# A change to a kernel

A Trainium2 kernel in raw Bass. Each change is traced through the code before it is run; then its result is given, and at the end why.

## The inputs

From the reference program:

~~~python
kernel_name = 'mk_dlrm_tower_d1_rec_r8_107fd1'
~~~

The reference program's inputs, by name, type and shape:

~~~text
dense_ctx: float32 [2048, 16]
ids: int32 [2048, 39]
tbl_0: float32 [125000, 64]
tbl_1: float32 [1250, 64]
tbl_2: float32 [1000, 64]
tbl_3: float32 [1000, 64]
tbl_4: float32 [1000, 64]
tbl_5: float32 [1000, 64]
tbl_6: float32 [1250, 64]
tbl_7: float32 [1250, 64]
tbl_8: float32 [1250, 64]
tbl_9: float32 [1000, 64]
tbl_10: float32 [1000, 64]
tbl_11: float32 [1250, 64]
tbl_12: float32 [1000, 64]
tbl_13: float32 [125000, 64]
tbl_14: float32 [12500, 64]
tbl_15: float32 [1250, 64]
tbl_16: float32 [1250, 64]
tbl_17: float32 [12500, 64]
tbl_18: float32 [125000, 64]
tbl_19: float32 [1000, 64]
tbl_20: float32 [1250, 64]
tbl_21: float32 [1000, 64]
tbl_22: float32 [12500, 64]
tbl_23: float32 [12500, 64]
tbl_24: float32 [1250, 64]
tbl_25: float32 [1250, 64]
tbl_26: float32 [1000, 64]
tbl_27: float32 [1250, 64]
tbl_28: float32 [1250, 64]
tbl_29: float32 [1250, 64]
tbl_30: float32 [1250, 64]
tbl_31: float32 [1250, 64]
tbl_32: float32 [12500, 64]
tbl_33: float32 [1250, 64]
tbl_34: float32 [1000, 64]
tbl_35: float32 [1250, 64]
tbl_36: float32 [1000, 64]
tbl_37: float32 [12500, 64]
tbl_38: float32 [12500, 64]
W_top1: float32 [144, 512]
b_top1: float32 [512]
W_top2: float32 [512, 256]
b_top2: float32 [256]
W_top3: float32 [256, 1]
L0_rec_inner_w: float32 [128, 39]
~~~

## The kernel

This version passes the check below.

~~~python
from contextlib import ExitStack
import concourse.bass as bass
import numpy as np
from concourse import mybir
F32 = mybir.dt.float32
BF16 = mybir.dt.bfloat16
F16 = mybir.dt.float16
F32R = mybir.dt.float32r
I32 = mybir.dt.int32
ALU = mybir.AluOpType
ACT = mybir.ActivationFunctionType
AX = mybir.AxisListType
P = 128
B, F, E, U = 2048, 39, 64, 128
D, H1, H2 = 16, 512, 256
TB = 128
NB = 2 * TB
STEPS = B // NB
KP = 125
PAIR_CH = [8] * 6 + [10]
PAIRS = len(PAIR_CH)
N_ONEHOT = 2 * PAIRS
MAX_CH = max(PAIR_CH)
PARTS = 3
J = 3
EG = 22
PITCH = J * EG
KT = J * F
UNITS = EG // 2
ORDER = [(g // 2, g % 2, j) for g in range(EG) for j in range(J) if g + EG * j < E]
QUADS = len(ORDER) // 4
FIRST_OF_UNIT = [min(n for n, o in enumerate(ORDER) if o[0] == u) for u in range(UNITS)] + [E]
XR = 4
SQ = 3
OHR = 3
STAGES = 4
HALVES = (slice(0, 4), slice(4, N_ONEHOT))
JOBS = [
    ("look", (0, 0), -0.9), ("look", (0, 1), -0.8), ("mlp", 0, 3), ("look", (1, 0), 3.5),
    ("look", (1, 1), 4.5), ("mlp", 1, 6.5), ("look", (2, 0), 7), ("look", (2, 1), 7),
    ("mlp", 2, 9.5), ("look", (3, 0), 10), ("look", (3, 1), 10.5), ("mlp", 3, 11.5),
    ("look", (4, 0), 12), ("look", (4, 1), 12.5), ("look", (5, 0), 13.5), ("look", (5, 1), 13.5),
    ("look", (6, 0), 15.5), ("look", (6, 1), 17),
]
assert len(JOBS) % 2 == 0
START = -4
TURN_AT = [-1.2, -1.2] + [2 * u - 4.3 for u in range(2, UNITS)]
TURN_LAG = 0.2
HIGH_LAG = -0.1
LOW_LAG = 0.5
QUAD_AT = [2 * ORDER[4 * q + 3][0] + ORDER[4 * q + 3][1] for q in range(QUADS)]
SQUARE_LAG = 0.1
ADD_LAG = 0.6
JOB_LAG = 0.4
FILL_LAG = 0.6
READ_LAG = -0.2
HOT_LEAD = 2.7
HOT_AT = [at - HOT_LEAD for kind, what, at in JOBS if kind == "look" and what[1] == 0]
CAST_AT = max(HOT_AT) + 1
def mlp_jobs(s):
    for n, (kind, part, at) in enumerate(JOBS):
        if kind == "mlp":
            yield n, max(at, EG - 0.6) if part >= 2 and isinstance(s, int) and s == STEPS - 1 else at
def last_in_ring(n, ring, slot):
    return max(m for m in range(n) if m % ring == slot)
def timetable(rows, s):
    steps = [(at + k * EG, k, name, n) for k in (-1, 0, 1) for at, name, n in rows(s + k)
             if START <= at + k * EG < START + EG]
    return [step[1:] for step in sorted(steps, key=lambda step: step[0])]
LOOKS = 2 * PAIRS
MLP_READS = [2, 4, 6, 7]
MLPS = MLP_READS[-1]
def build(nc, tables, ids, ids_by_field, dense_t, w_t, w1, b1, w2, b2, w3, out):
    with ExitStack() as ctx:
        def sb(name, shape, dt):
            return ctx.enter_context(nc.sbuf_tensor(name, shape, dt))
        def pb(name, shape, dt):
            return ctx.enter_context(nc.psum_tensor(name, shape, dt))
        def sem(name):
            return ctx.enter_context(nc.semaphore(name))
        x_all = sb("x_all", [P, 4, F * PITCH], F32)
        x = [x_all[:, k, :] for k in range(4)]
        x_slots = [t.rearrange("p (f c) -> p f c", c=PITCH) for t in x]
        stage = [x_all[0:KP, 2:4, :].rearrange("p k c -> p (k c)")[:, k * 2 * MAX_CH * E:][:, 0:2 * ch * E]
                 .rearrange("p (q c e) -> p q c e", q=2, c=ch)
                 for k, ch in [(n % STAGES, ch) for n, ch in enumerate(PAIR_CH)]]
        idx = [sb(f"idx{k}", [P, F], I32) for k in range(4)]
        idb = sb("idb", [KP, N_ONEHOT, NB], I32)
        idh = sb("idh", [KP, N_ONEHOT, NB], F16)
        onehot = [sb(f"onehot{k}", [KP, MAX_CH, 2, NB], BF16) for k in range(OHR)]
        table = [sb(f"table{k}", [KP, 2, ch, PARTS, E], BF16) for k, ch in enumerate(PAIR_CH)]
        row_no = {ch: sb(f"row_no{ch}", [KP, ch], F32) for ch in sorted(set(PAIR_CH))}
        xh = sb("xh", [KT, XR, 2, NB], F32R)
        xl = sb("xl", [KT, XR, 2, NB], F32R)
        wj = [sb(f"wj{j}", [KT, U], F32) for j in range(J)]
        wjh = [sb(f"wjh{j}", [KT, U], F32R) for j in range(J)]
        wjl = [sb(f"wjl{j}", [KT, U], F32R) for j in range(J)]
        ident = sb("ident", [P, P], F32)
        ones = sb("ones", [P, P], F32)
        sq = [sb(f"sq{k}", [P, 4 * NB], F32) for k in range(SQ)]
        acc_all = sb("acc_all", [P, 2, 4 * NB], F32)
        acc = [acc_all[:, k, :] for k in range(2)]
        z = [sb(f"z{k}", [P, NB], F32) for k in range(2)]
        dense = sb("dense", [P, B], F32R)
        dense_f = acc_all[0:D, :, :].rearrange("p k c -> p (k c)")
        y = [sb(f"y{k}", [1, NB], F32) for k in range(2)]
        w1z = sb("w1z", [P, H1], F32)
        w1d = sb("w1d", [P, H1], F32R)
        w2s = sb("w2s", [P, H1 // P, H2], F32)
        w3s = sb("w3s", [P, H2 // P], F32)
        b1s = sb("b1s", [P, H1 // P], F32)
        b2s = sb("b2s", [P, H2 // P], F32)
        h1 = sb("h1", [P, H1 // P, NB], F32)
        w1d_f = h1[0:D, 0:2, :].rearrange("p k c -> p (k c)")
        h2 = sb("h2", [P, H2 // P, NB], F32)
        delta = [pb(f"delta{k}", [P, 4 * NB], F32) for k in range(2)]
        turned = [pb(f"turned{k}", [P, 2, 2, TB], F32) for k in range(2)]
        side = [pb(f"side{k}", [P, 512], F32) for k in range(2)]
        idx_in = [sem(f"idx_in{k}") for k in range(4)]
        gathered = [sem(f"gathered{k}") for k in range(4)]
        idb_in = [sem(f"idb_in{half}") for half in range(2)]
        tables_in = [sem(f"tables_in{k}") for k in range(PAIRS)]
        wj_in = sem("wj_in")
        mlp_in = sem("mlp_in")
        rest_in = sem("rest_in")
        stored = [sem(f"stored{k}") for k in range(2)]
        pads_zero = sem("pads_zero")
        ones_set = sem("ones_set")
        wj_zero = sem("wj_zero")
        dense_zero = sem("dense_zero")
        ident_set = sem("ident_set")
        rows_set = sem("rows_set")
        part1 = sem("part1")
        rest1 = sem("rest1")
        part2 = sem("part2")
        split = sem("split")
        cast = sem("cast")
        hot = sem("hot")
        looked = sem("looked")
        filled = sem("filled")
        turned_up = sem("turned_up")
        xh_ready = sem("xh_ready")
        xl_ready = sem("xl_ready")
        dense_high = sem("dense_high")
        dense_low = sem("dense_low")
        wj_high = sem("wj_high")
        wj_low = sem("wj_low")
        projected = sem("projected")
        squared = sem("squared")
        summed = sem("summed")
        z_ready = sem("z_ready")
        mlp_done = sem("mlp_done")
        mlp_read = sem("mlp_read")
        out_row = out.rearrange("b o -> o b")
        at_units = lambda s: s * UNITS
        at_quads = lambda s: s * QUADS
        at_sums = lambda s: s * (QUADS - 1)
        at_looks = lambda s: (s + 1) * LOOKS
        at_pairs = lambda s: (s + 1) * PAIRS
        at_mlps = lambda s: (s - 1) * 4
        at_reads = lambda s: (s - 1) * MLPS
        def in_range(s, first=0, last=STEPS - 1):
            return not isinstance(s, int) or first <= s <= last
        def wait(eng, semaphore, value):
            if not isinstance(value, int) or value > 0:
                eng.wait_ge(semaphore, value)
        def supersteps(eng, step, first, last):
            assert (last - first) % 2 == 1
            with eng.Fori(0, (last - first + 1) // 2) as i:
                for k in range(2):
                    step(i * 2 + (first + k), (first + k) % 2)
        with nc.Block() as block:
            @block.sync
            def _(sp):
                def load_idx(s, k):
                    sp.dma_start(idx[k][:, :], ids[bass.ds((s * 2 + k % 2) * TB, TB), :]).then_inc(idx_in[k], 16)
                def load_idb(s):
                    for half, fields in enumerate(HALVES):
                        src = ids_by_field[fields, bass.ds(s * NB, NB)]
                        sp.dma_start(idb[:, fields, :], src.partition_broadcast(KP)).then_inc(idb_in[half], 16)
                load_idx(0, 0)
                load_idx(0, 1)
                load_idb(0)
                for k, ch in enumerate(PAIR_CH):
                    if k >= STAGES:
                        sp.wait_ge(split, k - STAGES + 1)
                    for q in range(2):
                        sp.dma_start(stage[k][:, q, :, :], tables[2 * k + q].rearrange("(p c) e -> p c e", c=ch)).then_inc(tables_in[k], 16)
                    if k == STAGES - 1:
                        sp.dma_start(dense_f[:, :], dense_t).then_inc(mlp_in, 16)
                        sp.dma_start(w1d_f[:, :], w1[P:P + D, :]).then_inc(mlp_in, 16)
                        sp.wait_ge(wj_zero, J)
                        for j in range(J):
                            sp.dma_start(wj[j][j:KT:J, :], w_t).then_inc(wj_in, 16)
                load_idx(1, 2)
                load_idx(1, 3)
                sp.wait_ge(cast, 2)
                load_idb(1)
                sp.dma_start(w1z[:, :], w1[0:P, :]).then_inc(rest_in, 16)
                sp.dma_start(w2s[:, :, :], w2.rearrange("(k p) n -> p k n", p=P)).then_inc(rest_in, 16)
                with nc.allow_non_contiguous_dma(reason="small vectors, once"):
                    sp.dma_start(w3s[:, :], w3.rearrange("(k p) o -> p (k o)", p=P)).then_inc(rest_in, 16)
                    sp.dma_start(b1s[:, :], b1.rearrange("(k p) -> p k", p=P)).then_inc(stored[0], 16)
                    sp.dma_start(b2s[:, :], b2.rearrange("(k p) -> p k", p=P)).then_inc(stored[1], 16)
                def step(s, p):
                    for k in (2 * p, 2 * p + 1):
                        sp.wait_ge(gathered[k], (s - p) * (8 * (F - N_ONEHOT)))
                        load_idx(s, k)
                    sp.wait_ge(cast, s * 2)
                    load_idb(s)
                supersteps(sp, step, 2, STEPS - 1)
                sp.wait_ge(cast, STEPS * 2)
                load_idb(STEPS - 1)
                for k in range(2):
                    sp.wait_ge(stored[k], 16 + 16 * (STEPS // 2))
            @block.gpsimd
            def _(pool):
                def gather(s, p, first=False):
                    if not first:
                        pool.wait_ge(turned_up, at_units(s - 1))
                    for k in (2 * p, 2 * p + 1):
                        pool.wait_ge(idx_in[k], 16 if first else s * 8 + (16 - 8 * p))
                        if not first:
                            pool.nop(nofuse=True)
                        for f in range(N_ONEHOT, F):
                            pool.indirect_dma_start(
                                x_slots[k][:, f, 0:E], None, tables[f],
                                bass.IndirectOffsetOnAxis(idx[k][:, f:f + 1], 0),
                            ).then_inc(gathered[k], 16)
                for ch, rows in row_no.items():
                    pool.iota(rows[:, :], [[1, ch]], base=0, channel_multiplier=ch,
                              allow_small_or_imprecise_dtypes=True).then_inc(rows_set, 1)
                pool.wait_ge(ones_set, 1)
                pool.affine_select(ident[:, :], ones[:, :], [[-1, P]], ALU.is_equal, 0.0,
                                   base=0, channel_multiplier=1).then_inc(ident_set, 1)
                gather(0, 0, first=True)
                pool.wait_ge(split, PAIRS)
                gather(1, 1, first=True)
                supersteps(pool, gather, 2, STEPS - 1)
            @block.tensor
            def _(pe):
                def free_bank(s, n):
                    known = isinstance(s, int)
                    for back in range(3):
                        for m in reversed(range(n if back == 0 else len(JOBS))):
                            kind, what = JOBS[m][:2]
                            there = not known or (s - back >= 1 if kind == "mlp" else -1 <= s - back < STEPS - 1)
                            if m % 2 == n % 2 and there:
                                if kind == "look":
                                    pe.wait_ge(filled, at_looks(s - back) + 2 * what[0] + what[1] + 1)
                                else:
                                    pe.wait_ge(mlp_read, at_reads(s - back) + MLP_READS[what])
                                return
                def look_up(s, n, k, h):
                    free_bank(s, n)
                    if h == 0:
                        pe.wait_ge(hot, at_pairs(s) + k + 1)
                    if isinstance(s, int) and s == -1 and h == 0:
                        pe.wait_ge(split, k + 1)
                    for q in range(2):
                        for c in range(PAIR_CH[k]):
                            mm = pe.matmul(side[n % 2][:, q * PARTS * E:(q + 1) * PARTS * E],
                                           onehot[k % OHR][:, c, q, h * TB:(h + 1) * TB],
                                           table[k][:, q, c, :, :].rearrange("p r e -> p (r e)"),
                                           start=c == 0, stop=c == PAIR_CH[k] - 1)
                    mm.then_inc(looked, 1)
                def mlp(s, n, part, p):
                    if part == 0:
                        pe.wait_ge(z_ready, s)
                    free_bank(s, n)
                    bank = side[n % 2]
                    if part < 2:
                        for m in range(2):
                            cols = slice((2 * part + m) * P, (2 * part + m + 1) * P)
                            o = bank[:, m * NB:(m + 1) * NB]
                            pe.matmul(o, w1z[:, cols], z[1 - p][:, :], start=True, stop=False)
                            mm = pe.matmul(o, w1d[:, cols], dense[:, bass.ds((s - 1) * NB, NB)],
                                           start=False, stop=True)
                    elif part == 2:
                        for m in range(2):
                            for k in range(H1 // P):
                                if m == 0:
                                    pe.wait_ge(mlp_read, at_reads(s) + k + 1)
                                mm = pe.matmul(bank[:, m * NB:(m + 1) * NB], w2s[:, k, m * P:(m + 1) * P],
                                               h1[:, k, :], start=k == 0, stop=k == H1 // P - 1)
                    else:
                        for k in range(H2 // P):
                            pe.wait_ge(mlp_read, at_reads(s) + MLP_READS[1] + k + 1)
                            mm = pe.matmul(bank[0:1, 0:NB], w3s[:, k:k + 1], h2[:, k, :],
                                           start=k == 0, stop=k == H2 // P - 1)
                    mm.then_inc(mlp_done, 1)
                def transpose(s, u, p):
                    if u == 0:
                        for k in (2 * p, 2 * p + 1):
                            pe.wait_ge(gathered[k], (s - p + 2) * (8 * (F - N_ONEHOT)))
                        pe.wait_ge(filled, at_looks(s))
                    wait(pe, xl_ready, at_units(s) + (u - 1 if u >= 2 else 0))
                    for g in range(2):
                        for h in range(2):
                            e0 = 2 * u + g
                            mm = pe.transpose(turned[u % 2][0:KT, g, h, :], x[2 * p + h][:, e0:e0 + EG * (KT - 1) + 1:EG],
                                              ident[:, :])
                    mm.then_inc(turned_up, 1)
                def project(s, group):
                    u, g = group // 2, group % 2
                    if g == 0:
                        pe.wait_ge(xl_ready, at_units(s) + u + 1)
                    for n in range(len(ORDER)):
                        if ORDER[n][:2] != (u, g):
                            continue
                        j = ORDER[n][2]
                        quad = n // 4
                        if n % 4 == 0:
                            wait(pe, squared, at_quads(s) + quad - 1)
                        o = delta[quad % 2][:, (n % 4) * NB:(n % 4 + 1) * NB]
                        pe.matmul(o, wjh[j][:, :], xh[:, u % XR, g, :], start=True, stop=False)
                        pe.matmul(o, wjh[j][:, :], xl[:, u % XR, g, :], start=False, stop=False)
                        mm = pe.matmul(o, wjl[j][:, :], xh[:, u % XR, g, :], start=False, stop=True)
                        if n % 4 == 3:
                            mm.then_inc(projected, 1)
                def rows(s):
                    todo = []
                    if in_range(s):
                        todo += [(TURN_AT[u] + TURN_LAG, "transpose", u) for u in range(UNITS)]
                        todo += [(g, "project", g) for g in range(EG)]
                    if in_range(s, last=STEPS - 2):
                        todo += [(at + JOB_LAG, "look up", n) for n, (kind, _, at) in enumerate(JOBS) if kind == "look"]
                    if in_range(s, first=1, last=STEPS):
                        todo += [(at + JOB_LAG, "mlp", n) for n, at in mlp_jobs(s)]
                    return todo
                def step(s, p):
                    for k, name, n in timetable(rows, s):
                        if name == "transpose":
                            transpose(s + k, n, (p + k) % 2)
                        elif name == "project":
                            project(s + k, n)
                        elif name == "look up":
                            look_up(s + k, n, *JOBS[n][1])
                        else:
                            mlp(s + k, n, JOBS[n][1], (p + k) % 2)
                pe.wait_ge(ident_set, 1)
                for n, (kind, what, _) in enumerate(JOBS):
                    if kind == "look":
                        look_up(-1, n, *what)
                pe.wait_ge(pads_zero, 2)
                pe.wait_ge(wj_low, J)
                step(-1, 1)
                step(0, 0)
                pe.wait_ge(pads_zero, 4)
                pe.wait_ge(dense_low, 4)
                pe.wait_ge(rest_in, 16 * 3)
                supersteps(pe, step, 1, STEPS - 2)
                step(STEPS - 1, 1)
                step(STEPS, 0)
            @block.scalar
            def _(act):
                def cast_ids(s, half):
                    fields = HALVES[half]
                    act.wait_ge(idb_in[half], s * 16 + 16)
                    if half == 0:
                        wait(act, hot, at_pairs(s - 1))
                    act.activation(idh[:, fields, :], idb[:, fields, :], ACT.Copy).then_inc(cast, 1)
                def free_xr(s, u):
                    last = u - XR if u >= XR else last_in_ring(UNITS, XR, u % XR)
                    wait(act, projected, at_quads(s if u >= XR else s - 1) + (FIRST_OF_UNIT[last + 1] - 1) // 4 + 1)
                def high_half(s, u):
                    act.wait_ge(turned_up, at_units(s) + u + 1)
                    free_xr(s, u)
                    act.activation(xh[:, u % XR, :, :], turned[u % 2][0:KT, :, :, :].rearrange("p g h b -> p g (h b)"),
                                   ACT.Copy).then_inc(xh_ready, 1)
                def square(s, quad, p):
                    act.wait_ge(projected, at_quads(s) + quad + 1)
                    if quad == 0:
                        to = acc[p]
                    else:
                        wait(act, summed, at_sums(s) + quad - 1 - (SQ - 1))
                        to = sq[(quad - 1) % SQ]
                    act.activation(to[:, :], delta[quad % 2][:, :], ACT.Square).then_inc(squared, 1)
                def read_mlp(s, n, part, p):
                    act.wait_ge(mlp_done, at_mlps(s) + part + 1)
                    bank = side[n % 2]
                    if part < 3:
                        to, bias = ((h1, b1s), (h1, b1s), (h2, b2s))[part]
                        for m in range(2):
                            k = 2 * part + m if part < 2 else m
                            act.activation(to[:, k, :], bank[:, m * NB:(m + 1) * NB], ACT.Relu,
                                           bias=bias[:, k:k + 1]).then_inc(mlp_read, 1)
                    else:
                        act.wait_ge(stored[1 - p], s * 8 + 8 * p)
                        act.activation(y[1 - p][:, :], bank[0:1, 0:NB], ACT.Copy).then_inc(mlp_read, 1)
                        act.wait_ge(mlp_read, at_reads(s) + MLPS)
                        act.dma_start(out_row[:, bass.ds((s - 1) * NB, NB)], y[1 - p][:, :]).then_inc(stored[1 - p], 16)
                def rows(s):
                    todo = []
                    if in_range(s):
                        todo += [(TURN_AT[u] + HIGH_LAG, "high half", u) for u in range(UNITS)]
                        todo += [(QUAD_AT[q] + SQUARE_LAG, "square", q) for q in range(QUADS)]
                    if in_range(s, first=1, last=STEPS):
                        todo += [(at + JOB_LAG + READ_LAG, "read mlp", n) for n, at in mlp_jobs(s)]
                    if in_range(s, last=STEPS - 2):
                        todo += [(CAST_AT + 0.1 * half, "cast ids", half) for half in range(2)]
                    return todo
                def step(s, p):
                    for k, name, n in timetable(rows, s):
                        if name == "high half":
                            high_half(s + k, n)
                        elif name == "square":
                            square(s + k, n, (p + k) % 2)
                        elif name == "read mlp":
                            read_mlp(s + k, n, JOBS[n][1], (p + k) % 2)
                        else:
                            cast_ids(s + k + 2, n)
                cast_ids(0, 0)
                cast_ids(0, 1)
                for k in range(PAIRS + 1):
                    if k < PAIRS:
                        act.wait_ge(tables_in[k], 32)
                        act.activation(table[k][:, :, :, 0, :], stage[k], ACT.Copy).then_inc(part1, 1)
                    if k:
                        act.wait_ge(rest1, k)
                        act.activation(table[k - 1][:, :, :, 1, :], stage[k - 1], ACT.Copy).then_inc(part2, 1)
                    if k == STAGES - 1:
                        act.wait_ge(wj_in, 16 * J)
                        for j in range(J):
                            act.activation(wjh[j][:, :], wj[j][:, :], ACT.Copy).then_inc(wj_high, 1)
                        act.wait_ge(mlp_in, 32)
                        act.wait_ge(dense_zero, 2)
                        act.activation(dense[0:D, :], dense_f[:, :], ACT.Copy).then_inc(dense_high, 1)
                        act.activation(dense[64:64 + D, :], dense_f[:, :], ACT.Copy).then_inc(dense_high, 1)
                        act.activation(w1d[0:D, :], w1d_f[:, :], ACT.Copy).then_inc(dense_high, 1)
                        act.activation(w1d[32:32 + D, :], w1d_f[:, :], ACT.Copy).then_inc(dense_high, 1)
                act.wait_ge(dense_low, 2)
                act.activation(dense[96:96 + D, :], dense[32:32 + D, :].bitcast(F32), ACT.Copy).then_inc(dense_low, 1)
                act.activation(w1d[96:96 + D, :], w1d[64:64 + D, :].bitcast(F32), ACT.Copy).then_inc(dense_low, 1)
                cast_ids(1, 0)
                cast_ids(1, 1)
                step(-1, 1)
                step(0, 0)
                for k in range(2):
                    act.wait_ge(stored[k], 16)
                supersteps(act, step, 1, STEPS - 2)
                step(STEPS - 1, 1)
                step(STEPS, 0)
            @block.vector
            def _(dve):
                def make_hot(s, k):
                    dve.wait_ge(cast, (s + 1) * 2 + (1 if 2 * k + 2 <= HALVES[0].stop else 2))
                    if k >= OHR:
                        dve.wait_ge(looked, at_looks(s) + 2 * (k - OHR) + 2)
                    elif not (isinstance(s, int) and s == -1):
                        dve.wait_ge(looked, at_looks(s - 1) + 2 * last_in_ring(PAIRS, OHR, k) + 2)
                    ch = PAIR_CH[k]
                    for c in range(ch):
                        ins = dve.tensor_scalar(onehot[k % OHR][:, c, :, :], idh[:, 2 * k:2 * k + 2, :],
                                                row_no[ch][:, c:c + 1], None, ALU.is_equal)
                    ins.then_inc(hot, 1)
                def low_half(s, u):
                    dve.wait_ge(xh_ready, at_units(s) + u + 1)
                    dve.tensor_tensor(xl[:, u % XR, :, :], turned[u % 2][0:KT, :, :, :].rearrange("p g h b -> p g (h b)"),
                                      xh[:, u % XR, :, :].bitcast(F32), ALU.subtract).then_inc(xl_ready, 1)
                def fill(s, n, k, h, p):
                    dve.wait_ge(looked, at_looks(s) + 2 * k + h + 1)
                    parts = side[n % 2][:, 0:2 * PARTS * E].rearrange("p (q r e) -> p q e r", q=2, r=PARTS)
                    dve.tensor_reduce(x_slots[2 * p + h][:, 2 * k:2 * k + 2, 0:E], parts, AX.X, ALU.add).then_inc(filled, 1)
                def add(s, quad, p):
                    if quad == 0:
                        return
                    dve.wait_ge(squared, at_quads(s) + quad + 1)
                    if quad > 1:
                        dve.wait_ge(summed, at_sums(s) + quad - 1)
                    dve.tensor_tensor(acc[p][:, :], acc[p][:, :], sq[(quad - 1) % SQ][:, :], ALU.add).then_inc(summed, 1)
                    if quad == QUADS - 1:
                        dve.wait_ge(summed, at_sums(s) + quad)
                        dve.tensor_reduce(z[p][:, :], acc[p][:, :].rearrange("p (e b) -> p b e", e=4), AX.X,
                                          ALU.add).then_inc(z_ready, 1)
                def rows(s):
                    todo = []
                    if in_range(s):
                        todo += [(TURN_AT[u] + LOW_LAG, "low half", u) for u in range(UNITS)]
                        todo += [(QUAD_AT[q] + ADD_LAG, "add", q) for q in range(QUADS)]
                    if in_range(s, last=STEPS - 2):
                        todo += [(at + FILL_LAG, "fill", n) for n, (kind, _, at) in enumerate(JOBS) if kind == "look"]
                        todo += [(HOT_AT[k], "make hot", k) for k in range(PAIRS)]
                    return todo
                def step(s, p):
                    for k, name, n in timetable(rows, s):
                        if name == "low half":
                            low_half(s + k, n)
                        elif name == "add":
                            add(s + k, n, (p + k) % 2)
                        elif name == "fill":
                            fill(s + k, n, *JOBS[n][1], (p + k + 1) % 2)
                        else:
                            make_hot(s + k, n)
                dve.memset(ones[:, :], 1.0).then_inc(ones_set, 1)
                for j in range(J):
                    dve.memset(wj[j][:, :], 0.0).then_inc(wj_zero, 1)
                for t in x_slots[0:2]:
                    dve.memset(t[:, :, E:PITCH], 0.0).then_inc(pads_zero, 1)
                dve.memset(w1d[:, :].bitcast(F32), 0.0).then_inc(dense_zero, 1)
                dve.memset(dense[:, :].bitcast(F32), 0.0).then_inc(dense_zero, 1)
                dve.wait_ge(rows_set, len(row_no))
                make_hot(-1, 0)
                make_hot(-1, 1)
                def fill_first(pair):
                    for n, (kind, what, _) in enumerate(JOBS):
                        if kind == "look" and what[0] == pair:
                            fill(-1, n, *what, 0)
                for k in range(PAIRS + 1):
                    if k < PAIRS:
                        dve.wait_ge(part1, k + 1)
                        dve.tensor_tensor(stage[k], stage[k], table[k][:, :, :, 0, :], ALU.subtract).then_inc(rest1, 1)
                    if k:
                        dve.wait_ge(part2, k)
                        dve.tensor_tensor(table[k - 1][:, :, :, 2, :], stage[k - 1], table[k - 1][:, :, :, 1, :],
                                          ALU.subtract).then_inc(split, 1)
                    if k == PAIRS - 2:
                        dve.wait_ge(wj_high, J)
                        for j in range(J):
                            dve.tensor_tensor(wjl[j][:, :], wj[j][:, :], wjh[j][:, :].bitcast(F32), ALU.subtract).then_inc(wj_low, 1)
                        dve.wait_ge(dense_high, 4)
                        dve.tensor_tensor(dense[32:32 + D, :], dense_f[:, :], dense[0:D, :].bitcast(F32), ALU.subtract).then_inc(dense_low, 1)
                        dve.tensor_tensor(w1d[64:64 + D, :], w1d_f[:, :], w1d[0:D, :].bitcast(F32), ALU.subtract).then_inc(dense_low, 1)
                    if k >= 2:
                        fill_first(k - 2)
                        if k < PAIRS:
                            make_hot(-1, k)
                fill_first(PAIRS - 1)
                dve.wait_ge(split, PAIRS)
                for t in x_slots[2:4]:
                    dve.memset(t[:, :, E:PITCH], 0.0).then_inc(pads_zero, 1)
                step(-1, 1)
                step(0, 0)
                supersteps(dve, step, 1, STEPS - 2)
                step(STEPS - 1, 1)
                step(STEPS, 0)
def kernel(**inputs):
    import concourse.bacc as bacc
    from concourse.bass_utils import run_bass_kernel_spmd as run
    nc = bacc.Bacc("TRN2", target_bir_lowering=False, num_devices=1)
    arrays = {}
    def put(name, a):
        a = np.ascontiguousarray(a)
        arrays[name] = a
        return nc.dram_tensor(name, a.shape, mybir.dt.from_np(a.dtype), kind="ExternalInput").ap()
    small = []
    for ch in PAIR_CH:
        small += [f for f in range(F) if inputs[f"tbl_{f}"].shape[0] == KP * ch and f not in small][:2]
    slots = small + [f for f in range(F) if f not in small]
    ids = np.asarray(inputs["ids"])
    tables = [put(f"tbl_{f}", inputs[f"tbl_{f}"]) for f in slots]
    args = [
        put("ids", ids[:, slots]),
        put("ids_by_field", ids[:, small].T),
        put("dense_t", np.asarray(inputs["dense_ctx"]).T),
        put("w_t", np.asarray(inputs["L0_rec_inner_w"])[:, slots].T),
    ]
    args += [put(n, inputs[n]) for n in ("W_top1", "b_top1", "W_top2", "b_top2", "W_top3")]
    out = nc.dram_tensor("out", (B, 1), F32, kind="ExternalOutput").ap()
    build(nc, tables, *args, out)
    r = run(nc, [arrays], core_ids=[0])
    return r.results[0]["out"]
~~~

## The check

Each version is built for the chip and then run in the instruction-level simulator with its race detector on. The run must end, and the outputs must be finite and agree with the reference within bounds. A version can fail by a data race, a semaphore race, a deadlock, NaN or inf, wrong values, a read of memory that it has not written, or a refusal by the build. The simulator fills memory that was never written with NaN and refuses most reads of bytes that still belong to an earlier tile.

## Change 1, to the kernel above

~~~diff
--- before.py
+++ after.py
@@ -27,12 +27,14 @@
 PITCH = J * EG
 KT = J * F
 UNITS = EG // 2
-ORDER = [(g // 2, g % 2, j) for g in range(EG) for j in range(J) if g + EG * j < E]
-QUADS = len(ORDER) // 4
-FIRST_OF_UNIT = [min(n for n, o in enumerate(ORDER) if o[0] == u) for u in range(UNITS)] + [E]
+ORDER = [(u, j) for u in range(UNITS) for j in range(J) if 2 * u + 1 + EG * j < E]
+QUADS = len(ORDER) // 2
+FIRST_OF_UNIT = [min(n for n, o in enumerate(ORDER) if o[0] == u) for u in range(UNITS)] + [E // 2]
 XR = 4
-SQ = 3
-OHR = 3
+XS = 3
+MOVES = 3 * J
+SQ = 2
+OHR = 2
 STAGES = 4
 HALVES = (slice(0, 4), slice(4, N_ONEHOT))
 JOBS = [
@@ -43,12 +45,14 @@
     ("look", (6, 0), 15.5), ("look", (6, 1), 17),
 ]
 assert len(JOBS) % 2 == 0
+LEAD = 5.2
 START = -4
-TURN_AT = [-1.2, -1.2] + [2 * u - 4.3 for u in range(2, UNITS)]
+TURN_AT = [max(2 * u - LEAD, 0.3 * u - 3.6) for u in range(UNITS)]
 TURN_LAG = 0.2
 HIGH_LAG = -0.1
 LOW_LAG = 0.5
-QUAD_AT = [2 * ORDER[4 * q + 3][0] + ORDER[4 * q + 3][1] for q in range(QUADS)]
+PAIR_AT = [2 * u + 0.6 * j for u, j in ORDER]
+QUAD_AT = [PAIR_AT[2 * q + 1] + 0.6 for q in range(QUADS)]
 SQUARE_LAG = 0.1
 ADD_LAG = 0.6
 JOB_LAG = 0.4
@@ -92,9 +96,10 @@
         row_no = {ch: sb(f"row_no{ch}", [KP, ch], F32) for ch in sorted(set(PAIR_CH))}
         xh = sb("xh", [KT, XR, 2, NB], F32R)
         xl = sb("xl", [KT, XR, 2, NB], F32R)
-        wj = [sb(f"wj{j}", [KT, U], F32) for j in range(J)]
-        wjh = [sb(f"wjh{j}", [KT, U], F32R) for j in range(J)]
-        wjl = [sb(f"wjl{j}", [KT, U], F32R) for j in range(J)]
+        xs = [sb(f"xs{k}", [3 * F, J, 2, NB], F32R) for k in range(XS)]
+        w3t = sb("w3t", [3 * F, U], F32)
+        wh3 = sb("wh3", [3 * F, U], F32R)
+        ws = sb("ws", [3 * F, U], F32R)
         ident = sb("ident", [P, P], F32)
         ones = sb("ones", [P, P], F32)
         sq = [sb(f"sq{k}", [P, 4 * NB], F32) for k in range(SQ)]
@@ -126,7 +131,6 @@
         stored = [sem(f"stored{k}") for k in range(2)]
         pads_zero = sem("pads_zero")
         ones_set = sem("ones_set")
-        wj_zero = sem("wj_zero")
         dense_zero = sem("dense_zero")
         ident_set = sem("ident_set")
         rows_set = sem("rows_set")
@@ -143,8 +147,10 @@
         xl_ready = sem("xl_ready")
         dense_high = sem("dense_high")
         dense_low = sem("dense_low")
-        wj_high = sem("wj_high")
-        wj_low = sem("wj_low")
+        stacked = [sem(f"stacked{k}") for k in range(XS)]
+        w_high = sem("w_high")
+        w_low = sem("w_low")
+        w_ready = sem("w_ready")
         projected = sem("projected")
         squared = sem("squared")
         summed = sem("summed")
@@ -159,6 +165,9 @@
         at_pairs = lambda s: (s + 1) * PAIRS
         at_mlps = lambda s: (s - 1) * 4
         at_reads = lambda s: (s - 1) * MLPS
+        def at_stack(s, u):
+            uses = len(range(u % XS, UNITS, XS))
+            return (s * uses + u // XS + 1) * (16 * MOVES)
         def in_range(s, first=0, last=STEPS - 1):
             return not isinstance(s, int) or first <= s <= last
         def wait(eng, semaphore, value):
@@ -189,9 +198,8 @@
                     if k == STAGES - 1:
                         sp.dma_start(dense_f[:, :], dense_t).then_inc(mlp_in, 16)
                         sp.dma_start(w1d_f[:, :], w1[P:P + D, :]).then_inc(mlp_in, 16)
-                        sp.wait_ge(wj_zero, J)
-                        for j in range(J):
-                            sp.dma_start(wj[j][j:KT:J, :], w_t).then_inc(wj_in, 16)
+                        for c in range(3):
+                            sp.dma_start(w3t[c * F:(c + 1) * F, :], w_t).then_inc(wj_in, 16)
                 load_idx(1, 2)
                 load_idx(1, 3)
                 sp.wait_ge(cast, 2)
@@ -202,15 +210,29 @@
                     sp.dma_start(w3s[:, :], w3.rearrange("(k p) o -> p (k o)", p=P)).then_inc(rest_in, 16)
                     sp.dma_start(b1s[:, :], b1.rearrange("(k p) -> p k", p=P)).then_inc(stored[0], 16)
                     sp.dma_start(b2s[:, :], b2.rearrange("(k p) -> p k", p=P)).then_inc(stored[1], 16)
+                def restack(s, u):
+                    if u >= XS or not (isinstance(s, int) and s == 0):
+                        last = u - XS if u >= XS else last_in_ring(UNITS, XS, u % XS)
+                        sp.wait_ge(projected, at_quads(s if u >= XS else s - 1) + (FIRST_OF_UNIT[last + 1] - 1) // 2 + 1)
+                    to = xs[u % XS]
+                    for ready, half, copies in ((xh_ready, xh, (0, 2)), (xl_ready, xl, (1,))):
+                        sp.wait_ge(ready, at_units(s) + u + 1)
+                        for c in copies:
+                            for j in range(J):
+                                sp.dma_start(to[c * F:(c + 1) * F, j, :, :].bitcast(F32),
+                                             half[j:KT:J, u % XR, :, :].bitcast(F32)).then_inc(stacked[u % XS], 16)
                 def step(s, p):
-                    for k in (2 * p, 2 * p + 1):
-                        sp.wait_ge(gathered[k], (s - p) * (8 * (F - N_ONEHOT)))
-                        load_idx(s, k)
-                    sp.wait_ge(cast, s * 2)
-                    load_idb(s)
-                supersteps(sp, step, 2, STEPS - 1)
-                sp.wait_ge(cast, STEPS * 2)
-                load_idb(STEPS - 1)
+                    for u in range(UNITS):
+                        restack(s, u)
+                        if u == 1 and s < STEPS - 2:
+                            for k in (2 * p, 2 * p + 1):
+                                sp.wait_ge(gathered[k], (s - p + 2) * (8 * (F - N_ONEHOT)))
+                                load_idx(s + 2, k)
+                        if u == 1 and s < STEPS - 1:
+                            sp.wait_ge(cast, s * 2 + 4)
+                            load_idb(min(s + 2, STEPS - 1))
+                for s in range(STEPS):
+                    step(s, s % 2)
                 for k in range(2):
                     sp.wait_ge(stored[k], 16 + 16 * (STEPS // 2))
             @block.gpsimd
@@ -301,28 +323,22 @@
                             mm = pe.transpose(turned[u % 2][0:KT, g, h, :], x[2 * p + h][:, e0:e0 + EG * (KT - 1) + 1:EG],
                                               ident[:, :])
                     mm.then_inc(turned_up, 1)
-                def project(s, group):
-                    u, g = group // 2, group % 2
-                    if g == 0:
-                        pe.wait_ge(xl_ready, at_units(s) + u + 1)
-                    for n in range(len(ORDER)):
-                        if ORDER[n][:2] != (u, g):
-                            continue
-                        j = ORDER[n][2]
-                        quad = n // 4
-                        if n % 4 == 0:
-                            wait(pe, squared, at_quads(s) + quad - 1)
-                        o = delta[quad % 2][:, (n % 4) * NB:(n % 4 + 1) * NB]
-                        pe.matmul(o, wjh[j][:, :], xh[:, u % XR, g, :], start=True, stop=False)
-                        pe.matmul(o, wjh[j][:, :], xl[:, u % XR, g, :], start=False, stop=False)
-                        mm = pe.matmul(o, wjl[j][:, :], xh[:, u % XR, g, :], start=False, stop=True)
-                        if n % 4 == 3:
-                            mm.then_inc(projected, 1)
+                def project(s, n):
+                    u, j = ORDER[n]
+                    if j == 0:
+                        pe.wait_ge(stacked[u % XS], at_stack(s, u))
+                    quad = n // 2
+                    if n % 2 == 0:
+                        wait(pe, squared, at_quads(s) + quad - 1)
+                    mm = pe.matmul(delta[quad % 2][:, (n % 2) * 2 * NB:(n % 2 + 1) * 2 * NB], ws[:, :],
+                                   xs[u % XS][:, j, :, :].rearrange("p g b -> p (g b)"), start=True, stop=True)
+                    if n % 2 == 1:
+                        mm.then_inc(projected, 1)
                 def rows(s):
                     todo = []
                     if in_range(s):
                         todo += [(TURN_AT[u] + TURN_LAG, "transpose", u) for u in range(UNITS)]
-                        todo += [(g, "project", g) for g in range(EG)]
+                        todo += [(PAIR_AT[n], "project", n) for n in range(len(ORDER))]
                     if in_range(s, last=STEPS - 2):
                         todo += [(at + JOB_LAG, "look up", n) for n, (kind, _, at) in enumerate(JOBS) if kind == "look"]
                     if in_range(s, first=1, last=STEPS):
@@ -343,7 +359,7 @@
                     if kind == "look":
                         look_up(-1, n, *what)
                 pe.wait_ge(pads_zero, 2)
-                pe.wait_ge(wj_low, J)
+                pe.wait_ge(w_ready, 2)
                 step(-1, 1)
                 step(0, 0)
                 pe.wait_ge(pads_zero, 4)
@@ -361,8 +377,10 @@
                         wait(act, hot, at_pairs(s - 1))
                     act.activation(idh[:, fields, :], idb[:, fields, :], ACT.Copy).then_inc(cast, 1)
                 def free_xr(s, u):
+                    if isinstance(s, int) and s == 0 and u < XR:
+                        return
                     last = u - XR if u >= XR else last_in_ring(UNITS, XR, u % XR)
-                    wait(act, projected, at_quads(s if u >= XR else s - 1) + (FIRST_OF_UNIT[last + 1] - 1) // 4 + 1)
+                    act.wait_ge(stacked[last % XS], at_stack(s if u >= XR else s - 1, last))
                 def high_half(s, u):
                     act.wait_ge(turned_up, at_units(s) + u + 1)
                     free_xr(s, u)
@@ -374,7 +392,7 @@
                         to = acc[p]
                     else:
                         wait(act, summed, at_sums(s) + quad - 1 - (SQ - 1))
-                        to = sq[(quad - 1) % SQ]
+                        to = sq[(p + quad - 1) % SQ]
                     act.activation(to[:, :], delta[quad % 2][:, :], ACT.Square).then_inc(squared, 1)
                 def read_mlp(s, n, part, p):
                     act.wait_ge(mlp_done, at_mlps(s) + part + 1)
@@ -420,15 +438,17 @@
                         act.wait_ge(rest1, k)
                         act.activation(table[k - 1][:, :, :, 1, :], stage[k - 1], ACT.Copy).then_inc(part2, 1)
                     if k == STAGES - 1:
-                        act.wait_ge(wj_in, 16 * J)
-                        for j in range(J):
-                            act.activation(wjh[j][:, :], wj[j][:, :], ACT.Copy).then_inc(wj_high, 1)
+                        act.wait_ge(wj_in, 16 * 3)
+                        act.activation(wh3[:, :], w3t[:, :], ACT.Copy).then_inc(w_high, 1)
+                        act.activation(ws[0:64, :], w3t[0:64, :], ACT.Copy).then_inc(w_ready, 1)
                         act.wait_ge(mlp_in, 32)
                         act.wait_ge(dense_zero, 2)
                         act.activation(dense[0:D, :], dense_f[:, :], ACT.Copy).then_inc(dense_high, 1)
                         act.activation(dense[64:64 + D, :], dense_f[:, :], ACT.Copy).then_inc(dense_high, 1)
                         act.activation(w1d[0:D, :], w1d_f[:, :], ACT.Copy).then_inc(dense_high, 1)
                         act.activation(w1d[32:32 + D, :], w1d_f[:, :], ACT.Copy).then_inc(dense_high, 1)
+                act.wait_ge(w_low, 1)
+                act.activation(ws[64:2 * F, :], w3t[64:2 * F, :], ACT.Copy).then_inc(w_ready, 1)
                 act.wait_ge(dense_low, 2)
                 act.activation(dense[96:96 + D, :], dense[32:32 + D, :].bitcast(F32), ACT.Copy).then_inc(dense_low, 1)
                 act.activation(w1d[96:96 + D, :], w1d[64:64 + D, :].bitcast(F32), ACT.Copy).then_inc(dense_low, 1)
@@ -468,7 +488,7 @@
                     dve.wait_ge(squared, at_quads(s) + quad + 1)
                     if quad > 1:
                         dve.wait_ge(summed, at_sums(s) + quad - 1)
-                    dve.tensor_tensor(acc[p][:, :], acc[p][:, :], sq[(quad - 1) % SQ][:, :], ALU.add).then_inc(summed, 1)
+                    dve.tensor_tensor(acc[p][:, :], acc[p][:, :], sq[(p + quad - 1) % SQ][:, :], ALU.add).then_inc(summed, 1)
                     if quad == QUADS - 1:
                         dve.wait_ge(summed, at_sums(s) + quad)
                         dve.tensor_reduce(z[p][:, :], acc[p][:, :].rearrange("p (e b) -> p b e", e=4), AX.X,
@@ -493,8 +513,6 @@
                         else:
                             make_hot(s + k, n)
                 dve.memset(ones[:, :], 1.0).then_inc(ones_set, 1)
-                for j in range(J):
-                    dve.memset(wj[j][:, :], 0.0).then_inc(wj_zero, 1)
                 for t in x_slots[0:2]:
                     dve.memset(t[:, :, E:PITCH], 0.0).then_inc(pads_zero, 1)
                 dve.memset(w1d[:, :].bitcast(F32), 0.0).then_inc(dense_zero, 1)
@@ -515,9 +533,8 @@
                         dve.tensor_tensor(table[k - 1][:, :, :, 2, :], stage[k - 1], table[k - 1][:, :, :, 1, :],
                                           ALU.subtract).then_inc(split, 1)
                     if k == PAIRS - 2:
-                        dve.wait_ge(wj_high, J)
-                        for j in range(J):
-                            dve.tensor_tensor(wjl[j][:, :], wj[j][:, :], wjh[j][:, :].bitcast(F32), ALU.subtract).then_inc(wj_low, 1)
+                        dve.wait_ge(w_high, 1)
+                        dve.tensor_tensor(ws[64:3 * F, :], w3t[64:3 * F, :], wh3[64:3 * F, :].bitcast(F32), ALU.subtract).then_inc(w_low, 1)
                         dve.wait_ge(dense_high, 4)
                         dve.tensor_tensor(dense[32:32 + D, :], dense_f[:, :], dense[0:D, :].bitcast(F32), ALU.subtract).then_inc(dense_low, 1)
                         dve.tensor_tensor(w1d[64:64 + D, :], w1d_f[:, :], w1d[0:D, :].bitcast(F32), ALU.subtract).then_inc(dense_low, 1)
~~~

### Trace

1. The hunks in order.
- Constants: `ORDER` lists (u, j), `QUADS = len(ORDER)//2`, sentinel `E // 2`, new `XS = 3` and `MOVES = 9`, `SQ` and `OHR` drop from 3 to 2.
- Times: new `TURN_AT`, `PAIR_AT`, `QUAD_AT`.
- Buffers: `wj/wjh/wjl` go; `xs[3]`, `w3t`, `wh3`, `ws` arrive.
- Semaphores: `wj_zero/wj_high/wj_low` go; `stacked[3]`, `w_high`, `w_low`, `w_ready` arrive, with `at_stack`.
- SP: `w3t` loads, `restack`, an unrolled `step`.
- PE: one matmul per (u, j), waiting on `stacked`; the `w_ready` wait.
- ACT: `free_xr` waits on `stacked`, the `sq` index gains `p`, weight copies change.
- DVE: the `sq` index, no `wj` memsets, one weight subtraction.

2. Space, bytes per partition. Old: x_all 41184, idx 624, idb 14336, idh 7168, onehot 30720, tables 44544, row_no 72, xh+xl 16384, weights 4608, ident+ones 1024, sq 12288, acc 8192, z 2048, dense 8192, y 2048, w1z+w1d 4096, w2s 4096, w3s/b1s/b2s 32, h1 4096, h2 2048: 207800. Change: xs +18432, onehot -10240, sq -4096, weights -3072, so +1024. Total 208824 against 212992 (about 208 KiB usable per the Trainium skill's SBUF page). About 4,000 bytes remain, enough for small alignment. PSUM is unchanged at 8 banks.

3. Counts. j=0 and j=1 hold for all 11 units (2·10+1+22=43). j=2 needs 2u+45<64, so u≤9. `ORDER` has 32 entries, `QUADS` is 16, and sentinel 32 is right. Each entry covers g=0,1, so all 64 columns are projected. A quad is two 512-column matmuls in separate banks of `delta`, each with start and stop true. `e=4` in the reduction still matches. QUADS is even, so `quad % 2` continues across steps.

4. Does the stacked algebra hold? Transposed row is 3f+j. `half[j:KT:J]` takes 39 rows, one per f, into `to[c*F:(c+1)*F, j]`. Copies 0 and 2 hold xh, copy 1 holds xl. `ws` rows 0:64 are high, 64:117 are first low, then `ws[64:2 * F]` (64:78) is overwritten high. The result is wh·xh + wh·xl + wl·xh, the old three products.

5. Weight order. SP adds 48 to `wj_in`; ACT waits 48, writes `wh3` (`w_high`) and `ws[0:64]` (`w_ready` 1). DVE waits `w_high`, writes rows 64:117, increments `w_low`. ACT waits `w_low`, writes 64:78, `w_ready` 2. PE waits 2. Starts are 0 and 64, and both DVE SBUF inputs start in one quadrant. `w3t` needs no zeroing because all 117 rows are loaded. All waits on `wj_zero`, `wj_high` and `wj_low` are gone with their increments.

6. Is the new DMA legal? The partition step of 3 is in dim 0, and both sides are viewed as F32, so no cast arises; the DMA page ties casts to GpSimd. The bits are already rounded by the F32R writes to xh and xl. Whether the builder wants an F32R producer for `xs` is not settled by a printed line; `dense` rows reaching a matmul are memset through an F32 bitcast, which is partial evidence only.

7. `stacked` counts. Per unit 3 copies × 3 j = 9 DMAs, 144 increments. Uses per slot: 4, 4, 3. at_stack(0,0)=144, (0,9)=576, (1,0)=720, (7,8)=24·144=3456. Could a later unit's partial increments fill the count? Reuse waits on `projected` of the earlier unit, and PE reached that only after the full `stacked` count. No mixture is possible.

8. Reuse of xs. restack(0,3): `FIRST_OF_UNIT[1]`=3, so 2//2+1=2, quad 1 ending at n=3, after unit 0's n=2. restack(1,0): last=9, `FIRST_OF_UNIT[10]`=30, 16·0+14+1=15, covering n=29. restack(s,1): last=10, quad 15, count 16. Matmuls complete in order, so the reads are over.

9. Reuse of xh and xl. high_half(u≥4) waits `stacked` of u-4; u=0..3 wait for 8, 9, 10, 7 of the previous step. That count implies both DMA reads and `xl_ready`, hence DVE's read of xh. DVE's xl write follows `xh_ready(s,u)`, after ACT's wait. At s=0, u<4 nothing preceded.

10. `sq` ring of 2. Sums per step are 15; global index 15s+quad-1 has parity (p+quad-1)%2 as coded on both engines. The wait value 15s+quad-2 is exactly the sum two earlier. Step 0 quads 1 and 2 give -1 and 0, skipped correctly.

11. `onehot` ring of 2. make_hot(k≥2) waits look(k-2,1); k=0 and 1 wait pairs 6 and 5 of the previous step. In the prologue make_hot(-1,2) follows fill_first(0). The schedule is tight: make_hot(5) stands at 10.8 on DVE and needs look(3,1), at 10.9 on PE. Is there a cycle? PE before 10.9 needs mlp2's read (ACT 9.7), squares up to quad 6 (ACT 9.3), low(5) at 5.3: all earlier than 10.8 in their queues. make_hot(6), 12.8, needs look(4,1), 12.9: its bank needs mlp3's read, ACT 11.7; look(4,0) needs fill(3,1), DVE 11.1. Project quad 9 at 12.0 needs square 7 at 10.7, whose neighbour high(8) needs T8 at 11.0 and `stacked` of unit 4 (step 9). No cycle.

12. SP joins the loop; does that deadlock? T(u) is at 2u-5 on PE for later u, high(u) at 2u-5.3. high(4), at 2.7, needs stacked(0), needing projection n=29 of the previous step at -2.8, which needs square 12, issued at 17.3 of that step. high(5), at 4.7, needs stacked(1), hence n=31 at -1.4, needing square 13 at -3.3. That square may sit behind high(1), which waits T1 at -3.0, before quad 15 starts at -2.0. project(3) at 6 needs projected 2, reached at n=3, time 2. A middle unit 7 needs unit 4's projection and low(7), both earlier. All close.

13. SP's inherited loads. At s=0: `gathered` 400 then load_idx(2), `cast` 4 then load_idb(2). Cast 4 comes before ACT's step(0). At s=5 the last load_idx is 7. At s=6 load_idb(7) repeats after cast 16, giving nine idb loads for nine casts. gathered(s) is already implied by T(s,0), so u=1 cannot stall on it for ever.

14. Step boundaries. Project u=9 at 18 lands at -4 in the next step, included once by `START <=`. A step's earliest item is at -3.7, not before `START`, so step(-1) is empty. Squares stay at least 1.3 before the quad that needs them. T0 at -3.4 follows the last fill at 17.6 of the previous step. In step(8) the delayed mlp 2 and 3 keep their order by stable sorting.

15. Forecast: pass. The riskiest new access is the DMA read of xh/xl against ACT's overwrite of xh and DVE's of xl, closed by `act.wait_ge(stacked[last % XS], at_stack(...))`. Residual risk lies in the builder's view of the F32-viewed writes to `xs`, and in the tight make_hot order of step 11.

Verdict before the run: it passes the check (chance of passing: 84 in 100).

### Result

The version passed the check.

## Why change 1 passed

A near version deadlocked:

~~~text
DeadlockException: Deadlock detected!
simulate(): machine quiescent with 9 timeline(s) still parked — deadlock:
  The program has branches, so an instruction said to be still to come may never run.
  Core 0: ACT is stuck at I-4362 (RegisterAlu, just before kernel.py:377): idb_in0 (Sem108) is 128 and must be >= 144. Everything found on this core that adds to it has run; SP I-809 (DMACopy, kernel.py:189) is the last in program order.
  Core 0: SP is stuck at I-1041 (DMACopy, kernel.py:222): xh_ready (Sem136) is 76 and must be >= 77. ACT I-3915 (Activation, kernel.py:386) adds 1 on each pass of its loop, and ACT is stuck in that loop at I-4362; 32 more instructions would add to it.
[cut]
~~~

From that version to this one:

~~~diff
--- before.py
+++ after.py
@@ -222,15 +222,16 @@
                                 sp.dma_start(to[c * F:(c + 1) * F, j, :, :].bitcast(F32),
                                              half[j:KT:J, u % XR, :, :].bitcast(F32)).then_inc(stacked[u % XS], 16)
-                def step(s, p, ids_too=True):
+                def step(s, p):
                     for u in range(UNITS):
                         restack(s, u)
-                        if u == 1 and ids_too:
+                        if u == 1 and s < STEPS - 2:
                             for k in (2 * p, 2 * p + 1):
                                 sp.wait_ge(gathered[k], (s - p + 2) * (8 * (F - N_ONEHOT)))
                                 load_idx(s + 2, k)
+                        if u == 1 and s < STEPS - 1:
                             sp.wait_ge(cast, s * 2 + 4)
-                            load_idb(s + 2)
+                            load_idb(min(s + 2, STEPS - 1))
                 for s in range(STEPS):
-                    step(s, s % 2, s + 2 < STEPS)
+                    step(s, s % 2)
                 for k in range(2):
                     sp.wait_ge(stored[k], 16 + 16 * (STEPS // 2))
~~~

The edit could most easily have broken in the ids_by_field loads, which share SP's queue with `restack`. ACT's timetable issues "cast ids" for s = 0 to 6 as `cast_ids(s + k + 2, n)`. With the two prologue casts that makes nine, for 0 to 8. The last waits `act.wait_ge(idb_in[half], s * 16 + 16)`, which is 144, so each half needs nine loads.

The near version loaded 0 and 1 in the prologue, then one load for each s with `s + 2 < STEPS`, s = 0 to 5. That is eight loads, or 128, which the message prints: "idb_in0 (Sem108) is 128 and must be >= 144", with everything found that adds to it already run. ACT stopped at time 13.8, ahead of `high_half(6, 10)` at 14.7. SP then waited in `restack(6, 10)` for `xh_ready` 77 and saw 76.

This version splits the guard. `if u == 1 and s < STEPS - 1` also loads at s = 6, and `load_idb(min(s + 2, STEPS - 1))` reloads block 7, which keeps the slice inside the array. The deciding rule comes from the code: each wait value must be reached by increments. The passing kernel before the change had the ninth load as `load_idb(STEPS - 1)` after its loop.

The SP, PE and ACT loop over `stacked` and `projected` also ran to its end.

The trace in hindsight. The forecast was right. Step 13 decided it: "nine idb loads for nine casts" recounts as two prologue loads plus seven for s = 0 to 6, exactly what the near version lacked. Steps 7 to 9 and 12 close the new ring, and their values recount: 144, 576, 720, 3456, and `projected` counts of 2, 15 and 16.



The result settles, for the build and simulator, the doubt of step 6 about F32-viewed DMA writes into `xs`, the tight `make_hot` order of step 11, and the fit of 208824 bytes in step 2. Step 6 rested on a guess about the builder. Behaviour on a chip is not run.

To carry over. When loads move into a loop with a new bound, count increments against the consumer's largest wait, including a surplus last consumer whose data is unused. Here ACT casts nine times for eight batches, so the load guard must allow a ninth.
